# A change to a kernel

A Trainium2 kernel in raw Bass. Each change is traced through the code before it is run; then its result is given, and at the end why.

## The inputs

The reference program's inputs, by name, type and shape:

~~~text
L0_attn_x: float32 [4, 512, 128]
L0_attn_WQ: float32 [128, 128]
L0_attn_WK: float32 [128, 128]
L0_attn_WV: float32 [128, 128]
L0_attn_WO: float32 [128, 128]
L0_ffn_Wr: float32 [128, 8]
L0_ffn_W1: float32 [8, 128, 512]
L0_ffn_b1: float32 [8, 512]
L0_ffn_W2: float32 [8, 512, 128]
L0_ffn_b2: float32 [8, 128]
L1_attn_ln1_g: float32 [128]
L1_attn_ln1_b: float32 [128]
L1_attn_Wq: float32 [128, 1024]
L1_attn_bq: float32 [1024]
L1_attn_Wk: float32 [128, 1024]
L1_attn_bk: float32 [1024]
L1_attn_Wv: float32 [128, 1024]
L1_attn_bv: float32 [1024]
L1_attn_Wg: float32 [128, 1024]
L1_attn_bg: float32 [1024]
L1_attn_decay_logit: float32 [16]
L1_attn_Wo: float32 [1024, 128]
L1_attn_bo: float32 [128]
L1_attn_ln2_g: float32 [128]
L1_attn_ln2_b: float32 [128]
L1_attn_W1: float32 [128, 512]
L1_attn_b1: float32 [512]
L1_attn_W2: float32 [512, 128]
L1_attn_b2: float32 [128]
L1_ffn_w1_w: float32 [512, 128]
L1_ffn_w1_s: float32 [512]
L1_ffn_w2_w: float32 [512, 128]
L1_ffn_w2_s: float32 [512]
L1_ffn_h1_w: float32 [512, 512]
L1_ffn_h1_s: float32 [512]
L1_ffn_h2_w: float32 [512, 512]
L1_ffn_h2_s: float32 [512]
L1_ffn_w3_w: float32 [128, 512]
L1_ffn_w3_s: float32 [128]
~~~

## The kernel

This version passes the check below. Parts that the changes do not touch are left out, as marked.

~~~python
from contextlib import ExitStack
import concourse.bass as bass
from concourse import mybir
ALU = mybir.AluOpType
ACT = mybir.ActivationFunctionType
AXX = mybir.AxisListType.X
F32 = mybir.dt.float32
F32R = mybir.dt.float32r
BF16 = mybir.dt.bfloat16
U32 = mybir.dt.uint32
P = 128
NB = 4
TB = 4
SEQ = TB * P
NT = NB * TB
H = 16
DK = P // H
NG = 4
E = 8
TOPK = 2
CAP = int(NB * SEQ * 1.25 / E)
SLOTS = TOPK * CAP
ST = SLOTS // P
HALF = SLOTS // 2
FF = 4
LF = 8
EPS = 1e-5
DUMP = E * SLOTS
NEG = -1e30
NM = 2 * NG
MXU = (0, 1, 3, 5)
OU = (2, 4, 6, 7)
ROWN = [(2, (0, 1)), (3, (0, 1)), (2, (2, 3)), (3, (2, 3)), (1, (0, 1, 2, 3)), (0, (0, 1, 2, 3))]
RSU = 1 + len(ROWN)
KC = [(0,), (1,), (2, 3)]
NK = len(KC)
OFF = [sum(SEQ - i * P for i in range(j)) for j in range(TB + 1)]
N_CONST = 4 * P + 16 + 2 * NT + 8 + 3
TURN2_AT = 5
COLS = [("ln1_g", 1), ("ln1_b", 1), ("ln2_g", 1), ("ln2_b", 1), ("bq", LF), ("bk", LF), ("bv", LF), ("bg", LF),
        ("decay_logit", LF), ("b1", FF), ("w1_s", FF), ("w2_s", FF), ("h1_s", FF), ("h2_s", FF), ("eb1", E * FF)]
COL = {}
# ... lines 43 to 46 left out
N_COLS = _at
ROWS = ["bo", "b2", "w3_s"] + [f"eb2_{e}" for e in range(E)]
ROW = {n: i for i, n in enumerate(ROWS)}
def TURN(b):
    return b * 3 + 3 if isinstance(b, int) and b == NB - 1 else b * 3 + 4
def VAR(b):
    return b * 4 + 4 if isinstance(b, int) and b == NB - 1 else b * 4 + 6
def build(nc, d):
    ctx = ExitStack()
    with ctx:
        def sb(name, shape, dt=F32):
            return ctx.enter_context(nc.sbuf_tensor(name, shape, dt))
        def sem(name):
            return ctx.enter_context(nc.semaphore(name))
        ps = ctx.enter_context(nc.psum_tensor("ps", [P, 8, 512], F32))
        X = sb("X", [P, NT, P])
# ... lines 63 to 67 left out
        slot_base = const[:, 4 * P:4 * P + 16]
# ... lines 69 to 75 left out
        trib = sb("trib", [P, P], BF16)
        onesb = sb("onesb", [P, P], BF16)
# ... lines 78 to 83 left out
        WQS = sb("WQS", [P, H, 4, DK])
        WKS = sb("WKS", [P, H, 4, DK])
        xnT = sb("xnT", [P, NB * SEQ])
        V = sb("V", [P, TB * H, 32])
        rq = sb("rq", [P, SEQ], F32R)
        rk = sb("rk", [P, SEQ], F32R)
        QS = sb("QS", [P, 2, SEQ], F32R)
        KS = sb("KS", [P, 2, SEQ], F32R)
        QM = sb("QM", [P, 2, SEQ], F32R)
        KP = sb("KP", [P, 2, 4, SEQ], F32R)
        mx = sb("mx", [P, TB, 4])
        MX = sb("MX", [P, TB, 4, 32], F32R)
        PTflat = sb("PT", [P, 4 * TB * SEQ])[:, :]
        PT = PTflat[:, 0:4 * OFF[TB]].rearrange("p (i n) -> p i n", i=4)
        rden = sb("rden", [P, TB * 4])
        O = sb("O", [P, TB, P])
        VR = sb("VR", [P, NT, P])
        OG = sb("OG", [P, SEQ])
        OT = sb("OT", [P, SEQ])
# ... lines 103 to 112 left out
        xn2T = sb("xn2T", [P, SEQ])
        lg = sb("lg", [P, TB, E])
        top = sb("top", [P, TB, 8])
        topi = sb("topi", [P, TB, 8], U32)
        topf = sb("topf", [P, 8])
        oh = sb("oh", [P, 8, 8])
        ohb = sb("ohb", [P, 8, 8], BF16)
        seen = sb("seen", [P, TB + 1, 16])
        seenb = sb("seenb", [P, TB, 16], BF16)
        rank = sb("rank", [P, 8, 8])
        sel = sb("sel", [P, 8, 8])
        keep = sb("keep", [P, 8])
        pos = sb("pos", [P, 8])
        pos2 = sb("pos2", [P, 8])
        posS = sb("posS", [P, 8], U32)
        posG = sb("posG", [P, 2 * NT], U32)
# ... lines 129 to 131 left out
        wts = sb("wts", [P, 2 * NT])
# ... lines 133 to 136 left out
        XS = PTflat[:, 2 * _w:2 * _w + _x].rearrange("p (s j n) -> p s j n", s=2, j=ST)
        XST = PTflat[:, 2 * _w + _x:2 * _w + 2 * _x].rearrange("p (s n) -> p s n", s=2)
        HT = sb("HT", [P, 2, FF, SLOTS])
        HTflat = HT[:, :, :, :].rearrange("p s f n -> p (s f n)")
        YS = zero[:, :].rearrange("p (s j n) -> p s j n", s=2, n=P)
        G = HTflat[:, 0:2 * NT * P].rearrange("p (n c) -> p n c", c=P)
# ... lines 143 to 162 left out
        xp = O[:, :, :]
# ... lines 164 to 169 left out
        xs_dram = nc.dram_tensor("xs_dram", [DUMP + TOPK * NB * SEQ, P], F32, kind="Internal").ap()
        ys_dram = nc.dram_tensor("ys_dram", [DUMP, P], F32, kind="Internal").ap()
# ... lines 172 to 175 left out
        setup = sem("setup")
# ... lines 177 to 191 left out
        oh_done, dl_done, ex_done, pos_done = sem("oh_done"), sem("dl_done"), sem("ex_done"), sem("pos_done")
        zeroed, scattered = sem("zeroed"), sem("scattered")
        ew_in = [sem(f"ew_in{s}") for s in range(2)]
        xs_in = [sem(f"xs_in{s}") for s in range(2)]
        xt_full, xt_done = sem("xt_full"), sem("xt_done")
        h_full, h_done = sem("h_full"), sem("h_done")
        y_full, y_done = sem("y_full"), sem("y_done")
        ys_out = [sem(f"ys_out{s}") for s in range(2)]
        gathered, rows_here = sem("gathered"), sem("rows_here")
        lC = sem("lC")
        v_paced, g_paced = sem("v_paced"), sem("g_paced")
        varC, rsC, lnC = sem("varC"), sem("rsC"), sem("lnC")
        t_full, t_done = sem("t_full"), sem("t_done")
        qkvg = sem("qkvg")
        v_done, k_done, g_done, q_done = sem("v_done"), sem("k_done"), sem("g_done"), sem("q_done")
# ... lines 207 to 210 left out
        hid_full, hid_done = sem("hid_full"), sem("hid_done")
# ... lines 212 to 214 left out
        tp_bank = bank[7]
        def tiles(ap):
            return ap.rearrange("p (t n) -> p t n", n=P)
        block = ctx.enter_context(nc.Block())
# ... lines 219 to 243 left out
            def load_weights(x, s):
                sp.wait_ge(y_full, x + 1)
                sp.dma_start(W1[:, s, :], d["eW1"][bass.ts(x, P), :]).then_inc(ew_in[s], 16)
                sp.dma_start(W2[:, s, :, :], d["eW2"][bass.ts(x, FF * P), :]
                             .rearrange("(f p) n -> p f n", p=P)).then_inc(ew_in[s], 16)
            def load_rows(x, s):
                sp.wait_ge(xt_full, x + 1)
                sp.dma_start(XS[:, s, :, :], xs_dram[bass.ts(x, SLOTS), :]
                             .rearrange("(j p) n -> p j n", p=P)).then_inc(xs_in[s], 16)
            def send(x, s):
                sp.wait_ge(y_done, x + 2)
                sp.dma_start(ys_dram[bass.ts(x, SLOTS), :].rearrange("(j p) n -> p j n", p=P),
                             YS[:, s, :, :]).then_inc(ys_out[s], 16)
# ... lines 257 to 275 left out
        def _(g):
            g.memset(zero[:, :], 0.0).then_inc(setup, 1)
            g.memset(mhalf[:, :], -0.5).then_inc(setup, 1)
            g.memset(V[:, :, :], 0.0).then_inc(setup, 1)
            g.memset(WQS[:, :, 3:4, :], 0.0).then_inc(setup, 1)
            g.memset(WKS[:, :, 3:4, :], 0.0).then_inc(setup, 1)
            g.memset(onesb[:, :], 1.0).then_inc(setup, 1)
            g.memset(seen[:, TB, :], 0.0).then_inc(setup, 1)
            g.wait_ge(setup, 7)
            def first_rsqrt(i, c):
                g.wait_ge(var0, i + 1)
                g.tensor_tensor(rstd0[:, c], veps0[:, c], mhalf[:, c], ALU.pow).then_inc(rs0, 1)
            first_rsqrt(0, slice(0, TB))
            g.wait_ge(w0_in, 80)
            for c in range(3):
                g.tensor_copy(WQS[:, :, c, :], wq[:, :].rearrange("p (h k) -> p h k", k=DK)).then_inc(setup, 1)
                g.tensor_copy(WKS[:, :, c, :], wk[:, :].rearrange("p (h k) -> p h k", k=DK)).then_inc(setup, 1)
            g.wait_ge(setup, 13)
            first_rsqrt(1, slice(TB, NT))
            g.memset(V[:, :, DK:DK + 1], 1.0).then_inc(setup, 1)
            g.wait_ge(setup, 14)
            def rsqrt(seen_sem, done_sem, value):
                g.wait_ge(seen_sem, value)
                g.tensor_tensor(rstd[:, :], veps[:, :], mhalf[:, 0:4], ALU.pow).then_inc(done_sem, 1)
            def scatter(b):
                g.wait_ge(pos_done, b + 1)
                g.sem_inc(g_paced, 1)
                for t in range(TB):
                    for k in range(TOPK):
                        g.indirect_dma_start(
                            out=xs_dram, out_offset=bass.IndirectOffsetOnAxis(ap=posS[:, 2 * t + k:2 * t + k + 1], axis=0),
                            in_=xn[:, t, :], in_offset=None).then_inc(scattered, 16)
            g.wait_ge(zeroed, 64)
            with g.Fori(0, NB) as b:
# ... lines 310 to 312 left out
            g.wait_ge(ys_out[1], 16 * E // 2)
            def gather(b):
                for i in range(2 * TB):
                    c = b * 2 * TB + i
                    g.indirect_dma_start(
                        out=G[:, c, :], out_offset=None, in_=ys_dram,
                        in_offset=bass.IndirectOffsetOnAxis(ap=posG[:, c:c + 1], axis=0)).then_inc(gathered, 16)
            def gather_end(b):
                g.wait_ge(gathered, 16 * 2 * TB * (b + 1))
                g.sem_inc(rows_here, 1)
            def add_bo(c):
                g.wait_ge(u_in, c + 1)
                g.tensor_tensor(ubo[:, :, :], u[:, :, :],
                                rows[:, ROW["bo"]:ROW["bo"] + 1, :].to_broadcast([P, TB, P]), ALU.add).then_inc(ubo_done, 1)
            def add_b2(c):
                g.wait_ge(rx_in, c + 1)
                g.tensor_tensor(rx[:, :, :], rx[:, :, :],
                                rows[:, ROW["b2"]:ROW["b2"] + 1, :].to_broadcast([P, TB, P]), ALU.add).then_inc(rx_done, 1)
            gather(0)
            gather_end(0)
            rsqrt(varC, rsC, 1)
            rsqrt(varC, rsC, 2)
            add_bo(0)
            gather(1)
            gather_end(1)
            rsqrt(varC, rsC, 3)
# ... lines 339 to 345 left out
            gather_end(3)
            def layer1(b, attn, prep):
                rsqrt(varC, rsC, VAR(b))
                if attn:
                    rsqrt(varC, rsC, VAR(b) + 1)
                    add_b2(b + 1)
                if prep:
                    rsqrt(varC, rsC, VAR(b) + 2)
                    rsqrt(varC, rsC, VAR(b) + 3)
                    add_bo(b + 2)
# ... lines 356 to 360 left out
        def _(act):
# ... lines 362 to 367 left out
            def keep_turned(b):
                act.wait_ge(tp0, b + 1)
                act.activation(xnT[:, b * SEQ:(b + 1) * SEQ], bank[4 + b % 2], ACT.Copy).then_inc(tc0, 1)
                act.wait_ge(vp0, b + 1)
                act.activation(VR[:, b * TB:(b + 1) * TB, :], tiles(bank[6 + b % 2]), ACT.Copy).then_inc(vc0, 1)
            def round_parts(b, g):
                slot = (g * RSU) % 2
                act.wait_ge(rs_full, b * NG * RSU + g * RSU + 1)
                act.activation(rq[:, :], ps[:, 2 * slot, :], ACT.Identity).then_inc(parts, 1)
                act.activation(rk[:, :], ps[:, 2 * slot + 1, :], ACT.Identity, bias=k_one).then_inc(parts, 1)
            def pad(b, g, i):
                act.wait_ge(rs_free, b * NG * RSU + g * RSU + 3)
                q = slice(32 * i, 32 * i + 32)
                act.activation(KP[q, g % 2, i, :], KS[q, g % 2, :], ACT.Identity).then_inc(padded, 1)
            def gate_exp(tb):
                act.wait_ge(dl_done, tb + 1)
                act.activation(ex[:, :], dl[:, :], ACT.Exp).then_inc(ex_done, 1)
            def store_sums(b, g):
                act.wait_ge(pv_done, b * 2 * NG + 2 * g + 4)
                act.activation(OG[:, :], bank[6], ACT.Identity).then_inc(og_done, 1)
# ... lines 388 to 424 left out
            with act.Fori(0, E // 2) as it:
                for s in range(2):
                    x = it * 2 + s
                    for f in range(FF):
                        act.wait_ge(h_full, x * FF + f + 1)
                        act.activation(HT[:, s, f, :].rearrange("p (a n) -> p a n", a=2),
                                       ps[:, 2 * (f % 2):2 * (f % 2) + 2, 0:HALF], ACT.Gelu,
                                       bias=cols[:, bass.ds(x * FF + (COL["eb1"] + f), 1)]).then_inc(h_done, 1)
            def col(name, f=0):
                return cols[:, COL[name] + f:COL[name] + f + 1]
            def turned(n, dst, **kw):
                act.wait_ge(t_full, n)
                act.activation(dst, bank[4], ACT.Identity, **kw).then_inc(t_done, 1)
            def attn_in(n):
                turned(n, aT[:, :], scale=col("ln1_g"), bias=col("ln1_b"))
            def ffn_in(n):
                turned(n, aT2, scale=col("ln2_g"), bias=col("ln2_b"))
            def vg(c, f):
                if f >= 2:
                    act.wait_ge(k_done, c * LF + f - 1)
                    act.wait_ge(q_done, c * LF + f - 1)
                act.wait_ge(qkvg, c * 4 * LF + 4 * f + 1)
                act.activation(vs[:, f % 2, :], bank[0], ACT.Identity, bias=col("bv", f)).then_inc(v_done, 1)
                act.wait_ge(qkvg, c * 4 * LF + 4 * f + 3)
                act.activation(gs[:, f % 2, :], bank[2], ACT.Sigmoid, bias=col("bg", f)).then_inc(g_done, 1)
            def layer1(b, attn, prep):
                def hidden(n, dst, **kw):
                    act.wait_ge(hid_full, b * 12 + n + 1)
                    act.activation(dst, bank[6 + n % 2], ACT.Gelu, **kw).then_inc(hid_done, 1)
                if attn:
                    vg(b + 1, 0)
                for f in range(FF):
                    hidden(f, hA[:, f, :], bias=col("b1", f))
                if attn:
                    for f in range(1, TURN2_AT):
                        vg(b + 1, f)
                turned(TURN(b), aT2)
                if attn:
                    for f in range(TURN2_AT, LF):
                        vg(b + 1, f)
                for f in range(FF):
                    act.wait_ge(a_full, b * 2 * FF + 2 * f + 1)
                    if f >= 2:
                        act.wait_ge(a_done, b * FF + f - 1)
                    act.activation(sl[:, f % 2, :], bank[f % 2], ACT.Silu, scale=col("w1_s", f)).then_inc(sl_done, 1)
                for f in range(FF):
                    hidden(4 + f, hB[:, f, :], scale=col("h1_s", f))
                if attn:
                    ffn_in(TURN(b) + 1)
                for f in range(FF):
                    hidden(8 + f, hA[:, f, :], scale=col("h2_s", f))
                if prep:
                    attn_in(TURN(b) + 2)
            attn_in(1)
            for f in range(LF):
                vg(0, f)
            attn_in(2)
            ffn_in(3)
            with act.Fori(0, NB - 2) as b:
                layer1(b, True, True)
            layer1(NB - 2, True, False)
            layer1(NB - 1, False, False)
        @block.vector
        def _(v):
# ... lines 489 to 498 left out
                def __init__(self, s, n, it):
                    self.s, self.n, self.it, self.k = s, n, it, 0
                def __call__(self, ins):
                    self.k += 1
                    ins.then_inc(self.s, 1)
                    v.wait_ge(self.s, self.it * self.n + self.k)
            def ln_stats(src, link, var_s):
                v.sem_inc(v_paced, 1)
                for t in range(TB):
                    ins = v.bn_stats(stats[:, t, :], src(t))
                link(ins)
                v.sem_inc(v_paced, 1)
                for t in range(TB):
                    ins = v.bn_aggr(mv[:, t, :], stats[:, t, :])
                link(ins)
                v.tensor_scalar(veps[:, :], mv[:, :, 1], EPS, None, ALU.add).then_inc(var_s, 1)
            def ln_apply(src, dst, rs_s, value, done):
                v.wait_ge(rs_s, value)
                for t in range(TB):
                    ins = v.tensor_scalar(dst(t), src(t), mv[:, t, 0:1], rstd[:, t:t + 1], ALU.subtract, ALU.mult)
                ins.then_inc(done, 1)
            def layernorm(src, dst, link, var_s, rs_s, value, done):
                ln_stats(src, link, var_s)
                ln_apply(src, dst, rs_s, value, done)
# ... lines 523 to 526 left out
            def first_norm(b):
                dst = (xn, O)[b % 2]
                v.wait_ge(rs0, min(b, 1) + 1)
                if b >= 2:
                    v.wait_ge(tp0, b - 1)
                for t in range(b * TB, (b + 1) * TB):
                    ins = v.tensor_scalar(dst[:, t % TB, :], X[:, t, :], mv0[:, t, 0:1], rstd0[:, t:t + 1],
                                          ALU.subtract, ALU.mult)
                ins.then_inc(xn0, 1)
            for ts in (range(0, TB), range(TB, NT)):
# ... lines 537 to 548 left out
                for t in ts:
                    ins = v.bn_aggr(mv0[:, t, :], stats0[:, t, :])
                o0(ins)
                c = slice(ts[0], ts[-1] + 1)
                v.tensor_scalar(veps0[:, c], mv0[:, c, 1], EPS, None, ALU.add).then_inc(var0, 1)
            NLA = 2 * NG
            NLT = 22
            def make_parts(b, g):
                u0 = g * RSU
                slot = u0 % 2
                v.wait_ge(parts, b * 2 * NG + 2 * g + 2)
                v.scalar_tensor_tensor(out=QS[:, g % 2, :], in0=rq[:, :].bitcast(F32), scalar=q_part,
                                       in1=ps[:, 2 * slot, :], op0=ALU.mult, op1=ALU.add)
                v.scalar_tensor_tensor(out=KS[:, g % 2, :], in0=rk[:, :].bitcast(F32), scalar=k_part,
                                       in1=ps[:, 2 * slot + 1, :], op0=ALU.mult, op1=ALU.add).then_inc(rs_free, 1)
            def row_max(b, g, n):
                t, heads = ROWN[n]
                use = g * RSU + 1 + n
                slot = use % 2
                v.wait_ge(rs_full, b * NG * RSU + use + 1)
                if len(heads) == 2:
                    scores = ps[:, 2 * slot:2 * slot + 2, 0:(t + 1) * P]
                else:
                    scores = ps[:, 2 * slot:2 * slot + 2, :].rearrange("p a n -> p (a n)")[:, 0:4 * (t + 1) * P]
                    scores = scores.rearrange("p (i n) -> p i n", i=4)
                v.tensor_reduce(mx[:, t, heads[0]:heads[-1] + 1], scores, AXX, ALU.max).then_inc(rs_free, 1)
            def minus_max(b, g, link):
                v.wait_ge(rs_free, b * NG * RSU + (g + 1) * RSU + 2)
                link(v.tensor_scalar(MX[:, :, :, 24], mx[:, :, :], -1.0, None, ALU.mult))
                v.scalar_tensor_tensor(out=MX[:, :, :, 25], in0=mx[:, :, :], scalar=-1.0,
                                       in1=MX[:, :, :, 24].bitcast(F32), op0=ALU.mult,
                                       op1=ALU.subtract).then_inc(mx_done, 1)
            def add_max(b, g):
                v.wait_ge(m_full, b * NM + MXU[g] + 1)
                v.tensor_tensor(QM[:, g % 2, :], QS[:, g % 2, :].bitcast(F32), tp_bank, ALU.add).then_inc(m_done, 1)
            def attention(b, tail, following):
                link = Order(lA, NLA, b)
                def normalise(g):
                    v.wait_ge(m_full, b * NM + OU[g] + 1)
                    o = tp_bank.rearrange("p (t i k) -> p t i k", t=TB, i=4)
                    rd = rden[:, :].rearrange("p (t i) -> p t i", t=TB)
                    link(v.reciprocal(rd, o[:, :, :, DK]))
                    for t in range(TB):
                        ins = v.tensor_tensor(
                            O[:, t, g * 32:(g + 1) * 32].rearrange("p (i k) -> p i k", k=DK), o[:, t, :, 0:DK],
                            rd[:, t, :].rearrange("p (i a) -> p i a", a=1).to_broadcast([P, 4, DK]), ALU.mult)
                    ins.then_inc(m_done, 1)
# ... lines 596 to 614 left out
            TAIL_AT = {(0, -1): ("turn",), (0, 3): ("stats",), (1, -1): ("norm", "turn2"), (1, 3): ("choose",), (2, -1): ("place",)}
            def tail_of(b):
                link = Order(lT, NLT, b)
                def xt(t):
                    return X[:, bass.ds(b * TB + t, 1), :].rearrange("p a n -> p (a n)")
                def piece(name):
                    parts_of[name]()
                def turn():
                    v.wait_ge(e_full, b * 5 + 1)
                    v.tensor_copy(OT[:, :], tp_bank).then_inc(e_done, 1)
                def stats_():
                    v.wait_ge(e_full, b * 5 + 2)
                    xb = X[:, bass.ts(b, TB), :]
                    v.tensor_tensor(xb, tiles(tp_bank), xb, ALU.add).then_inc(e_done, 1)
                    v.wait_ge(e_done, b * 5 + 2)
                    ln_stats(xt, link, varA)
                def norm():
                    v.wait_ge(scattered, b * 16 * TOPK * TB)
                    ln_apply(xt, lambda t: xn[:, t, :], rsA, b + 1, xnA)
                def turn2():
                    v.wait_ge(e_full, b * 5 + 3)
                    v.tensor_copy(xn2T[:, :], tp_bank).then_inc(e_done, 1)
                def choose():
                    v.wait_ge(e_full, b * 5 + 4)
                    v.tensor_copy(lg[:, :, :], tp_bank[:, 0:TB * E].rearrange("p (t e) -> p t e", e=E)).then_inc(e_done, 1)
                    v.wait_ge(e_done, b * 5 + 4)
                    v.sem_inc(v_paced, 1)
# ... lines 642 to 648 left out
                    v.tensor_tensor(dl[:, :], top[:, :, 1], top[:, :, 0], ALU.subtract).then_inc(dl_done, 1)
                    link(v.tensor_copy(topf[:, :].rearrange("p (t k) -> p t k", k=2), topi[:, :, 0:2]))
                    link(v.tensor_tensor(oh[:, :, :],
                                         iota8.rearrange("p (a e) -> p a e", a=1).to_broadcast([P, 8, 8]),
                                         topf[:, :].rearrange("p (n a) -> p n a", a=1).to_broadcast([P, 8, 8]),
                                         ALU.is_equal))
                    ohv = oh[:, :, :].rearrange("p (t k) e -> p t (k e)", k=2)
                    v.tensor_copy(ohb[:, :, :], oh[:, :, :])
                    link(v.tensor_copy(seen[:, 0, :], seen[:, TB, :]))
                    for t in range(TB):
                        link(v.tensor_tensor(seen[:, t + 1, :], seen[:, t, :], ohv[:, t, :], ALU.add))
                    v.tensor_copy(seenb[:, :, :], seen[:, 0:TB, :]).then_inc(oh_done, 1)
                def place():
                    v.wait_ge(e_full, b * 5 + 5)
                    link(v.tensor_copy(rank[:, :, :], tp_bank[:, 0:64].rearrange("p (n e) -> p n e", e=8)))
                    link(v.scalar_tensor_tensor(out=sel[:, :, :], in0=rank[:, :, :], scalar=float(CAP),
                                                in1=oh[:, :, :], op0=ALU.is_le, op1=ALU.mult))
                    link(v.tensor_reduce(keep[:, :], sel[:, :, :], AXX, ALU.add))
                    rv = rank[:, :, :].rearrange("p (t k) e -> p t (k e)", k=2)
                    link(v.tensor_tensor(rv, rv, slot_base.rearrange("p (a n) -> p a n", a=1).to_broadcast([P, TB, 16]), ALU.add))
                    link(v.tensor_tensor(rank[:, :, :], rank[:, :, :], oh[:, :, :], ALU.mult))
                    link(v.tensor_reduce(pos[:, :], rank[:, :, :], AXX, ALU.add))
                    db = dump_row[:, bass.ts(b, 2 * TB)]
                    v.tensor_tensor(posG[:, bass.ts(b, 2 * TB)], pos[:, :], keep[:, :], ALU.mult)
                    link(v.tensor_tensor(pos2[:, :], pos[:, :], db, ALU.subtract))
                    link(v.tensor_tensor(pos2[:, :], pos2[:, :], keep[:, :], ALU.mult))
                    v.tensor_tensor(posS[:, :], pos2[:, :], db, ALU.add).then_inc(pos_done, 1)
                    v.wait_ge(ex_done, b + 1)
                    link(v.tensor_scalar(w1t[:, :], ex[:, :], 1.0, None, ALU.add))
                    link(v.reciprocal(w1t[:, :], w1t[:, :]))
                    wb = wts[:, bass.ts(b, 2 * TB)].rearrange("p (t k) -> p t k", k=2)
                    kb = keep[:, :].rearrange("p (t k) -> p t k", k=2)
                    v.tensor_tensor(wb[:, :, 0], w1t[:, :], kb[:, :, 0], ALU.mult)
                    link(v.tensor_tensor(w1t[:, :], w1t[:, :], ex[:, :], ALU.mult))
                    v.tensor_tensor(wb[:, :, 1], w1t[:, :], kb[:, :, 1], ALU.mult).then_inc(e_done, 1)
                    assert link.k == NLT, link.k
                parts_of = {"turn": turn, "stats": stats_, "norm": norm, "turn2": turn2, "choose": choose, "place": place}
# ... lines 686 to 702 left out
            def store_rows(x, s):
                v.wait_ge(xt_full, x + 3)
                v.tensor_copy(XST[:, s, 0:512], bank[6])
                v.tensor_copy(XST[:, s, 512:SLOTS], bank[7][:, 0:P]).then_inc(xt_done, 1)
            def add_b2(x, s, n):
                v.wait_ge(y_full, x + 3)
                v.wait_ge(ys_out[s], n * 16)
                b2 = rows[:, bass.ds(x + ROW["eb2_0"], 1), :]
                v.tensor_tensor(YS[:, s, 0:4, :], tiles(bank[4]), b2.to_broadcast([P, 4, P]), ALU.add)
                v.tensor_tensor(YS[:, s, 4:5, :], tiles(bank[5][:, 0:P]), b2, ALU.add).then_inc(y_done, 1)
            store_rows(0, 0)
            with v.Fori(0, E // 2 - 1) as it:
# ... lines 715 to 719 left out
            add_b2(E - 2, 0, E // 2 - 1)
            add_b2(E - 1, 1, E // 2 - 1)
            def prepare(c, ln, link):
                def tile_x(t):
                    return X[:, bass.ds(c * TB + t, 1), :].rearrange("p a n -> p (a n)")
                def combine():
                    v.wait_ge(rows_here, c + 1)
                    for k in range(2):
                        for t in range(TB):
                            xt = tile_x(t)
                            gt = G[:, bass.ds(c * 2 * TB + (2 * t + k), 1), :].rearrange("p a n -> p (a n)")
                            wt = wts[:, bass.ds(c * 2 * TB + (2 * t + k), 1)]
                            ins = v.scalar_tensor_tensor(out=xt, in0=gt, scalar=wt, in1=xt, op0=ALU.mult, op1=ALU.add)
                        link(ins)
                def stats1():
                    ln_stats(tile_x, link, varC)
                def apply1(first=isinstance(c, int) and c == 0):
                    if not first:
                        v.wait_ge(ubo_done, c)
                    ln_apply(tile_x, lambda t: u[:, t, :], rsC, ln + 1, u_in)
                def stats2():
                    v.wait_ge(u_in, c + 1)
                    ln_stats(lambda t: u[:, t, :], link, varC)
                def apply2():
                    ln_apply(lambda t: u[:, t, :], lambda t: xp[:, t, :], rsC, ln + 2, lnC)
                return [combine, stats1, apply1, stats2, apply2]
            def attend(c, f, link):
                fb = f % 2
                v.wait_ge(qkvg, c * 4 * LF + 4 * f + 2)
                v.wait_ge(v_done, c * LF + f + 1)
                v.scalar_tensor_tensor(out=kv[:, :], in0=bank[1], scalar=cols[:, COL["bk"] + f:COL["bk"] + f + 1],
                                       in1=vs[:, fb, :], op0=ALU.add, op1=ALU.mult).then_inc(k_done, 1)
                v.wait_ge(k_done, c * LF + f + 1)
                link(v.tensor_tensor_scan(st[:, fb, :], decay[:, f:f + 1].to_broadcast([P, SEQ]), kv[:, :], 0.0,
                                          ALU.mult, ALU.add))
                v.wait_ge(qkvg, c * 4 * LF + 4 * f + 4)
                v.wait_ge(g_done, c * LF + f + 1)
                v.scalar_tensor_tensor(out=qg[:, fb, :], in0=bank[3], scalar=cols[:, COL["bq"] + f:COL["bq"] + f + 1],
                                       in1=gs[:, fb, :], op0=ALU.add, op1=ALU.mult).then_inc(q_done, 1)
                v.wait_ge(q_done, c * LF + f + 1)
                v.scalar_tensor_tensor(out=oT[:, f, :], in0=qg[:, fb, :], scalar=0.125, in1=st[:, fb, :],
                                       op0=ALU.mult, op1=ALU.mult).then_inc(o_ready, 1)
            def residual(c, row, ln, link):
                v.wait_ge(row_full, row)
                v.wait_ge(ubo_done, c + 1)
                v.tensor_tensor(r[:, :, :], tiles(bank[5]), ubo[:, :, :], ALU.add).then_inc(row_done, 1)
                v.wait_ge(row_done, row)
                ln_stats(lambda t: r[:, t, :], link, varC)
                v.tensor_tensor(rx[:, :, :], r[:, :, :], X[:, bass.ts(c, TB), :], ALU.add).then_inc(rx_in, 1)
                ln_apply(lambda t: r[:, t, :], lambda t: xn[:, t, :], rsC, ln + 1, lnC)
            def layer1(b, attn, prep, link):
                xb = X[:, bass.ts(b, TB), :]
                def tile_x(t):
                    return X[:, bass.ds(b * TB + t, 1), :].rearrange("p a n -> p (a n)")
                def second():
                    v.wait_ge(row_full, b * 3 + 2)
                    v.wait_ge(rx_done, b + 1)
                    v.tensor_tensor(xb, tiles(bank[5]), rx[:, :, :], ALU.add).then_inc(row_done, 1)
                    v.wait_ge(row_done, b * 3 + 2)
                    ln_stats(tile_x, link, varC)
                def second_apply():
                    ln_apply(tile_x, lambda t: xn[:, t, :], rsC, VAR(b), lnC)
                if attn:
                    attend(b + 1, 0, link)
                    attend(b + 1, 1, link)
                second()
                if attn:
                    attend(b + 1, 2, link)
                second_apply()
                if attn:
                    for f in range(3, LF):
                        attend(b + 1, f, link)
                for f in range(FF):
                    v.wait_ge(a_full, b * 2 * FF + 2 * f + 2)
                    v.wait_ge(sl_done, b * FF + f + 1)
                    v.scalar_tensor_tensor(out=hA[:, f, :], in0=bank[2 + f % 2],
                                           scalar=cols[:, COL["w2_s"] + f:COL["w2_s"] + f + 1],
                                           in1=sl[:, f % 2, :], op0=ALU.mult, op1=ALU.mult).then_inc(a_done, 1)
                if attn:
                    residual(b + 1, b * 3 + 3, VAR(b), link)
                if prep:
                    for piece in prepare(b + 2, VAR(b) + 1, link):
                        piece()
                v.wait_ge(row_full, b * 3 + (4 if attn else 3))
                v.wait_ge(out_done, b * 16)
                v.tensor_tensor(yo[:, :, :], tiles(bank[5]),
                                rows[:, ROW["w3_s"]:ROW["w3_s"] + 1, :].to_broadcast([P, TB, P]),
                                ALU.mult).then_inc(row_done, 1)
                v.wait_ge(row_done, b * 3 + (4 if attn else 3))
                v.tensor_tensor(yo[:, :, :], yo[:, :, :], xb, ALU.add).then_inc(y_out, 1)
            link = Order(lP, 0, 0)
            for piece in prepare(0, 0, link):
                piece()
            pieces = prepare(1, 2, link)
            for f in range(LF):
                attend(0, f, link)
                if f >= 2 and pieces:
                    pieces.pop(0)()
            residual(0, 1, 4, link)
            NLC = LF + 2 + 2 + 2 + 4
            with v.Fori(0, NB - 2) as b:
                link = Order(lC, NLC, b)
                layer1(b, True, True, link)
                assert link.k == NLC, link.k
            link = Order(lE, 0, 0)
            layer1(NB - 2, True, False, link)
            layer1(NB - 1, False, False, link)
        @block.tensor
        def _(pe):
# ... lines 829 to 845 left out
            def tail_of(b):
                def piece(name):
                    if name == "turn":
                        for t in range(TB):
                            mm = pe.transpose(tp_bank[:, t * P:(t + 1) * P], O[:, t, :], ident)
                    elif name == "wo":
                        pe.wait_ge(e_done, b * 5 + 1)
                        for t in range(TB):
                            mm = pe.matmul(tp_bank[:, t * P:(t + 1) * P], OT[:, t * P:(t + 1) * P], wo[:, :],
                                           start=True, stop=True)
                    elif name == "turn2":
                        pe.wait_ge(xnA, b + 1)
                        for t in range(TB):
                            mm = pe.transpose(tp_bank[:, t * P:(t + 1) * P], xn[:, t, :], ident)
                    elif name == "logits":
                        pe.wait_ge(e_done, b * 5 + 3)
                        for t in range(TB):
                            mm = pe.matmul(tp_bank[:, t * E:(t + 1) * E], xn2T[:, t * P:(t + 1) * P], wr[:, :],
                                           start=True, stop=True)
                    else:
                        pe.wait_ge(oh_done, b + 1)
                        pe.wait_ge(e_done, b * 5 + 4)
                        for t in range(TB):
                            c = slice(t * 16, (t + 1) * 16)
                            pe.matmul(tp_bank[:, c], trib[:, :], ohb[:, 2 * t:2 * t + 2, :].rearrange("p k e -> p (k e)"),
                                      start=True, stop=False)
                            mm = pe.matmul(tp_bank[:, c], onesb[:, :], seenb[:, t, :], start=False, stop=True)
                    mm.then_inc(e_full, 1)
                return piece
            def slot_of(b, use):
                pe.wait_ge(rs_free, b * NG * RSU + use + 1)
                return use % 2
            def project(b, g):
                s = slot_of(b, g * RSU)
                x = xnT[:, bass.ts(b, SEQ)]
                pe.matmul(ps[:, 2 * s, :], WQS[:, 4 * g:4 * g + 4, :, :].rearrange("p h c k -> p (h c k)"), x,
                          start=True, stop=True)
                pe.matmul(ps[:, 2 * s + 1, :], WKS[:, 4 * g:4 * g + 4, :, :].rearrange("p h c k -> p (h c k)"), x,
                          start=True, stop=True).then_inc(rs_full, 1)
# ... lines 885 to 900 left out
                def claim(m, e):
                    pe.wait_ge(m_done, b * NM + m)
                    if tail:
                        pe.wait_ge(e_done, (b - 1) * 5 + e)
                def turn_max(g):
                    claim(MXU[g], (0, 2, 4, 5)[g])
                    pe.wait_ge(mx_done, b * NG + g + 1)
                    for t in range(TB):
                        mm = pe.transpose(tp_bank[:, t * P:(t + 1) * P],
                                          MX[:, t, :, :].rearrange("p i c -> p (i c)").bitcast(F32), ident)
                    mm.then_inc(m_full, 1)
                def key_scores(g, i, cs):
                    for c in cs:
                        n = (g * 4 + i) * NK + c
                        pe.wait_ge(exp_done, b * H * NK + n + 1)
                        for j in KC[c]:
                            at = OFF[j] - OFF[KC[c][0]]
                            pe.matmul(ps[:, 4 + n % 2, at:at + SEQ - j * P], KP[:, g % 2, i, j * P:(j + 1) * P],
                                      QM[:, g % 2, j * P:SEQ], start=True, stop=False)
                            mm = pe.matmul(ps[:, 4 + n % 2, at:at + P], identb[:, :], maskTb[:, :],
                                           start=False, stop=True)
                        mm.then_inc(ts_full, 1)
# ... lines 923 to 935 left out
                def turn_out(g):
                    claim(OU[g], (3, 5, 5, 5)[g])
                    pe.wait_ge(og_done, b * NG + g + 1)
                    for t in range(TB):
                        mm = pe.transpose(tp_bank[:, t * P:(t + 1) * P], OG[:, t * P:(t + 1) * P], ident)
                    mm.then_inc(m_full, 1)
                def piece(m, e, name):
                    if tail:
                        claim(m, e)
                        tail(name)
                def ahead(g):
                    return (b, g + 1) if g < NG - 1 else (b + 1, 0) if following else None
# ... lines 948 to 993 left out
            def turn_rows(x, s, n):
                pe.wait_ge(xs_in[s], n * 16)
                pe.wait_ge(xt_done, x + 1)
                for j in range(ST):
                    mm = pe.transpose(bank[6 + j // 4][:, (j % 4) * P:(j % 4 + 1) * P], XS[:, s, j, :], ident)
                mm.then_inc(xt_full, 1)
# ... lines 1000 to 1024 left out
            pe.wait_ge(y_done, E + 1)
            def turn(n, src):
                pe.wait_ge(lnC, n)
                pe.wait_ge(t_done, n - 1)
                for t in range(TB):
                    mm = pe.transpose(bank[4][:, t * P:(t + 1) * P], src[:, t, :], ident)
                mm.then_inc(t_full, 1)
            def to_rows(row, src, w, n):
                pe.wait_ge(row_done, row - 1)
                for t in range(TB):
                    for f in range(n):
                        mm = pe.matmul(bank[5][:, t * P:(t + 1) * P], src[:, f, t * P:(t + 1) * P], w[:, f, :],
                                       start=(f == 0), stop=(f == n - 1))
                mm.then_inc(row_full, 1)
            def project1(c, f):
                for m, (n, done) in enumerate((("Wv", v_done), ("Wk", k_done), ("Wg", g_done), ("Wq", q_done))):
                    pe.wait_ge(done, c * LF + f)
                    pe.matmul(bank[m], lw[n][:, f * P:(f + 1) * P], aT[:, :], start=True, stop=True).then_inc(qkvg, 1)
            def layer1(b, attn, prep):
                def hidden(n, products):
                    pe.wait_ge(hid_done, b * 12 + n)
                    for i, (w, x) in enumerate(products):
                        mm = pe.matmul(bank[6 + n % 2], w, x, start=(i == 0), stop=(i == len(products) - 1))
                    mm.then_inc(hid_full, 1)
                if attn:
                    pe.wait_ge(t_done, TURN(b) - 1)
                    project1(b + 1, 0)
                for f in range(FF):
                    hidden(f, [(lw1[:, f * P:(f + 1) * P], aT2)])
                if attn:
                    project1(b + 1, 1)
                pe.wait_ge(hid_done, b * 12 + 5)
                to_rows(b * 3 + 2, hA, lw2, FF)
                if attn:
                    for f in range(2, TURN2_AT):
                        project1(b + 1, f)
                turn(TURN(b), xn)
                if attn:
                    for f in range(TURN2_AT, LF):
                        project1(b + 1, f)
                pe.wait_ge(t_done, TURN(b))
                for f in range(FF):
                    if f >= 2:
                        pe.wait_ge(sl_done, b * FF + f - 1)
                        pe.wait_ge(a_done, b * FF + f - 1)
                    elif attn:
                        pe.wait_ge((v_done, k_done)[f], (b + 2) * LF)
                        pe.wait_ge((g_done, q_done)[f], (b + 2) * LF)
                    pe.matmul(bank[f % 2], fw1[:, f * P:(f + 1) * P], aT2, start=True, stop=True).then_inc(a_full, 1)
                    pe.matmul(bank[2 + f % 2], fw2[:, f * P:(f + 1) * P], aT2, start=True, stop=True).then_inc(a_full, 1)
                if attn:
                    pe.wait_ge(o_ready, (b + 2) * LF)
                    to_rows(b * 3 + 3, oT, lwo, LF)
                pe.wait_ge(a_done, b * FF + FF)
                for f in range(FF):
                    hidden(4 + f, [(fh1[:, c, f * P:(f + 1) * P], hA[:, c, :]) for c in range(FF)])
                if attn:
                    turn(TURN(b) + 1, xn)
                pe.wait_ge(hid_done, b * 12 + 9)
                for f in range(FF):
                    hidden(8 + f, [(fh2[:, c, f * P:(f + 1) * P], hB[:, c, :]) for c in range(FF)])
                if prep:
                    turn(TURN(b) + 2, xp)
                pe.wait_ge(hid_done, b * 12 + 13)
                to_rows(b * 3 + (4 if attn else 3), hA, fw3, FF)
            turn(1, xp)
            pe.wait_ge(t_done, 1)
            for f in range(LF):
                project1(0, f)
            turn(2, xp)
            pe.wait_ge(o_ready, LF)
            to_rows(1, oT, lwo, LF)
            turn(3, xn)
            pe.wait_ge(t_done, 3)
            with pe.Fori(0, NB - 2) as b:
                layer1(b, True, True)
            layer1(NB - 2, True, False)
            layer1(NB - 1, False, False)
def shape_constants():
    import numpy as np
# ... lines 1105 to 1127 left out
def kernel(**inputs):
# ... lines 1129 to 1151 left out
    d = {k[3:]: nc.dram_tensor(k, v.shape, mybir.dt.from_np(v.dtype), kind="ExternalInput").ap() for k, v in arrays.items()}
    d["out"] = nc.dram_tensor("out_dram", (NT * P, P), F32, kind="ExternalOutput").ap()
# ... lines 1154 to 1157 left out
~~~

## The check

Each version is built for the chip and then run in the instruction-level simulator with its race detector on. The run must end, and the outputs must be finite and agree with the reference within bounds. A version can fail by a data race, a semaphore race, a deadlock, NaN or inf, wrong values, a read of memory that it has not written, or a refusal by the build. The simulator fills memory that was never written with NaN and refuses most reads of bytes that still belong to an earlier tile.

## Change 1, to the kernel above

~~~diff
--- before.py
+++ after.py
@@ -197,6 +197,7 @@
         h_full, h_done = sem("h_full"), sem("h_done")
         y_full, y_done = sem("y_full"), sem("y_done")
         ys_out = [sem(f"ys_out{s}") for s in range(2)]
+        rows_in = [sem(f"rows_in{t}") for t in range(TB)]
         gathered, rows_here = sem("gathered"), sem("rows_here")
         lC = sem("lC")
         v_paced, g_paced = sem("v_paced"), sem("g_paced")
@@ -318,7 +319,7 @@
                         out=G[:, c, :], out_offset=None, in_=ys_dram,
                         in_offset=bass.IndirectOffsetOnAxis(ap=posG[:, c:c + 1], axis=0)).then_inc(gathered, 16)
             def gather_end(b):
-                g.wait_ge(gathered, 16 * 2 * TB * (b + 1))
+                g.wait_ge(gathered, 16 * 2 * TB * b)
                 g.sem_inc(rows_here, 1)
             def add_bo(c):
                 g.wait_ge(u_in, c + 1)
@@ -328,8 +329,11 @@
                 g.wait_ge(rx_in, c + 1)
                 g.tensor_tensor(rx[:, :, :], rx[:, :, :],
                                 rows[:, ROW["b2"]:ROW["b2"] + 1, :].to_broadcast([P, TB, P]), ALU.add).then_inc(rx_done, 1)
-            gather(0)
-            gather_end(0)
+            for t in range(TB):
+                for c in (2 * t, 2 * t + 1):
+                    g.indirect_dma_start(
+                        out=G[:, c, :], out_offset=None, in_=ys_dram,
+                        in_offset=bass.IndirectOffsetOnAxis(ap=posG[:, c:c + 1], axis=0)).then_inc(rows_in[t], 16)
             rsqrt(varC, rsC, 1)
             rsqrt(varC, rsC, 2)
             add_bo(0)
@@ -451,8 +455,6 @@
                 def hidden(n, dst, **kw):
                     act.wait_ge(hid_full, b * 12 + n + 1)
                     act.activation(dst, bank[6 + n % 2], ACT.Gelu, **kw).then_inc(hid_done, 1)
-                if attn:
-                    vg(b + 1, 0)
                 for f in range(FF):
                     hidden(f, hA[:, f, :], bias=col("b1", f))
                 if attn:
@@ -475,10 +477,12 @@
                     hidden(8 + f, hA[:, f, :], scale=col("h2_s", f))
                 if prep:
                     attn_in(TURN(b) + 2)
+                    vg(b + 2, 0)
             attn_in(1)
             for f in range(LF):
                 vg(0, f)
             attn_in(2)
+            vg(1, 0)
             ffn_in(3)
             with act.Fori(0, NB - 2) as b:
                 layer1(b, True, True)
@@ -723,7 +727,7 @@
                 def tile_x(t):
                     return X[:, bass.ds(c * TB + t, 1), :].rearrange("p a n -> p (a n)")
                 def combine():
-                    v.wait_ge(rows_here, c + 1)
+                    v.wait_ge(rows_here, c)
                     for k in range(2):
                         for t in range(TB):
                             xt = tile_x(t)
@@ -780,7 +784,6 @@
                 def second_apply():
                     ln_apply(tile_x, lambda t: xn[:, t, :], rsC, VAR(b), lnC)
                 if attn:
-                    attend(b + 1, 0, link)
                     attend(b + 1, 1, link)
                 second()
                 if attn:
@@ -807,15 +810,26 @@
                                 ALU.mult).then_inc(row_done, 1)
                 v.wait_ge(row_done, b * 3 + (4 if attn else 3))
                 v.tensor_tensor(yo[:, :, :], yo[:, :, :], xb, ALU.add).then_inc(y_out, 1)
+                if prep:
+                    attend(b + 2, 0, link)
             link = Order(lP, 0, 0)
-            for piece in prepare(0, 0, link):
+            for t in range(TB):
+                v.wait_ge(rows_in[t], 32)
+                for k in range(2):
+                    c = 2 * t + k
+                    link(v.scalar_tensor_tensor(out=X[:, t, :], in0=G[:, c, :], scalar=wts[:, c:c + 1],
+                                                in1=X[:, t, :], op0=ALU.mult, op1=ALU.add))
+            for piece in prepare(0, 0, link)[1:]:
                 piece()
             pieces = prepare(1, 2, link)
             for f in range(LF):
                 attend(0, f, link)
-                if f >= 2 and pieces:
+                if f in (3, 5):
                     pieces.pop(0)()
+            for piece in pieces:
+                piece()
             residual(0, 1, 4, link)
+            attend(1, 0, link)
             NLC = LF + 2 + 2 + 2 + 4
             with v.Fori(0, NB - 2) as b:
                 link = Order(lC, NLC, b)
@@ -1046,9 +1060,7 @@
                     for i, (w, x) in enumerate(products):
                         mm = pe.matmul(bank[6 + n % 2], w, x, start=(i == 0), stop=(i == len(products) - 1))
                     mm.then_inc(hid_full, 1)
-                if attn:
-                    pe.wait_ge(t_done, TURN(b) - 1)
-                    project1(b + 1, 0)
+                pe.wait_ge(t_done, TURN(b) - (2 if prep or not attn else 1))
                 for f in range(FF):
                     hidden(f, [(lw1[:, f * P:(f + 1) * P], aT2)])
                 if attn:
@@ -1087,15 +1099,19 @@
                     turn(TURN(b) + 2, xp)
                 pe.wait_ge(hid_done, b * 12 + 13)
                 to_rows(b * 3 + (4 if attn else 3), hA, fw3, FF)
+                if prep:
+                    pe.wait_ge(t_done, TURN(b) + 2)
+                    project1(b + 2, 0)
             turn(1, xp)
             pe.wait_ge(t_done, 1)
             for f in range(LF):
                 project1(0, f)
-            turn(2, xp)
             pe.wait_ge(o_ready, LF)
             to_rows(1, oT, lwo, LF)
+            turn(2, xp)
+            pe.wait_ge(t_done, 2)
+            project1(1, 0)
             turn(3, xn)
-            pe.wait_ge(t_done, 3)
             with pe.Fori(0, NB - 2) as b:
                 layer1(b, True, True)
             layer1(NB - 2, True, False)
~~~

### Trace

1. The hunks, in order.
- `rows_in`: four new semaphores, one per tile of batch 0.
- `gather_end(b)`: the wait on `gathered` falls from 128(b+1) to 128b.
- `gather(0)`/`gather_end(0)` become eight indirect DMAs into `G[:, 0..7]`, two per `rows_in[t]`.
- ACT: `vg(b+1, 0)` leaves the head of `layer1`. It reappears as `vg(b + 2, 0)` at the tail under `prep`, and as `vg(1, 0)` between `attn_in(2)` and `ffn_in(3)`.
- Vector: `combine` waits for `rows_here` ≥ c; `attend(…, 0)` moves to the previous layer's tail; batch 0 is combined tile by tile; the prologue pieces are respaced.
- PE: `project1(b+1, 0)` moves to the tail. The wait at the head of `layer1` becomes `TURN(b) - (2 if prep or not attn else 1)`. `turn(2)` moves behind `to_rows(1)`, `project1(1, 0)` is added, and `pe.wait_ge(t_done, 3)` after `turn(3)` goes away.

2. Gather counts. Batch 0 no longer adds to `gathered`, so after `gather(1)` the total is 8·16 = 128, and `gather_end(1)` waits for 128·1. For b=3 the total is 384 = 128·3. `rows_here` is now first raised by `gather_end(1)`, to 1; `combine` for c=1 waits for 1, and for c=3 it waits for 3. Some calls lie in lines left out, but every printed pair is shifted by exactly one batch. Counts agree.

3. Batch 0's rows. Could the vector engine read `G[:, 2t]` early? Each `rows_in[t]` gets 16 from each of two DMAs, and `v.wait_ge(rows_in[t], 32)` needs both full increments. The Trainium skill's DMA page says that only the full count means all data landed; 32 is the full total, and no third DMA uses that semaphore. `wts[:, c:c + 1]` is a [P,1] scalar as in `combine`, and each update of `X[:, t, :]` goes through `link`, which waits. Then `prepare(0, 0, link)[1:]` skips only `combine`. Closed.

4. Prologue order on vector. Attends 0..3, `combine(1)`, attends 4 and 5, `stats1` (varC 3), attends 6 and 7, then `apply1`, `stats2` (varC 4), `apply2` (lnC 2), then `residual(0, 1, 4)` (varC 5, lnC 3). The order of the `varC` increments is what it was, so the numbered `rsqrt` calls still match. `apply1` waits for `ubo_done` ≥ 1 from `add_bo(0)`, which precedes `gather(1)` on GpSimd. `apply2(1)` writes `xp`, read by `turn(1)`: `attend(0, 0)` waits for `qkvg`, which comes after that turn on PE. No cycle shows.

5. Prologue on PE. `to_rows(1)` follows `pe.wait_ge(o_ready, LF)`; `turn(2)` waits for `lnC` 2 and `t_done` 1; then `t_done` 2 and `project1(1, 0)`. `attn_in(2)` rewrites `aT` after `t_full` 2, behind all of `project1(0, *)`. `vg(1, 0)` rewrites `vs[:, 0]` and `gs[:, 0]`, last read by `attend(0, 6)`; PE's wait for `o_ready` 8 precedes the `qkvg` increments that release it. Closed by that wait.

6. Tail `project1(b + 2, 0)`. Banks 0..3 were last used by the `fw1`/`fw2` products. Their readers are Silu and the `hA` product; PE has passed `pe.wait_ge(a_done, b * FF + FF)`, and each `a_done` follows its `sl_done`. `aT` is covered by `pe.wait_ge(t_done, TURN(b) + 2)`. Vector's `attend(b + 2, 0)` rewrites `oT[:, 0]` after `residual` saw the row product's `row_full`. Banks and buffers are safe.

7. Link count in the loop. Attend links: seven in the body plus one at the tail, 8 = LF. `combine` gives 2 and four `ln_stats` give 8. The total is 18, and NLC = 8+2+2+2+4 = 18. The assertion holds.

8. Now the wait at the head of `layer1` on PE. What does `hidden(f, [(lw1[...], aT2)])` need? `aT2` as written by the latest `ffn_in`. Within the loop, `TURN(b) = 3b + 4`, and the layer makes turns 3b+4 (plain into `aT2`), 3b+5 (`ffn_in`) and 3b+6 (`attn_in`). At the head of layer b+1, the `ffn_in` is therefore turn 3b+5 = TURN(b+1) − 2. For b=1: TURN = 7, needed 5, waited 5; moreover PE already waited for 6 at the tail of layer 0. Good for b=1.

9. First trip, b=0. The prologue makes turn 1 (`attn_in`), turn 2 (`attn_in`) and turn 3 (`ffn_in(3)`), so the needed value is `t_done` ≥ 3, that is TURN(0) − 1. The new wait has `prep` true: 4 − 2 = 2. That value was already reached at `pe.wait_ge(t_done, 2)` before `project1(1, 0)`. The removed line `pe.wait_ge(t_done, 3)` was the other guard, and the old head wait `TURN(b) - 1` = 3 was a second one; both are gone.

10. Does anything else order it? `t_done` carries no initial offset: the wait for 1 after `turn(1)` means one activation finished. After `turn(3)` issues its transposes and raises `t_full` to 3, PE goes to `layer1(0)`, passes `t_done` ≥ 2, and reaches `hidden(0, …)`, whose only wait is `pe.wait_ge(hid_done, b * 12 + n)` = 0. The matmul then reads `aT2`. ACT's `ffn_in(3)` waits for `t_full` 3, then `act.activation(dst, bank[4], ACT.Identity, ...)` writes `aT2` with `t_done` 3. PE has no wait on that increment before hidden 0. The write and the read run on two engines, both released by the end of `turn(3)`, and nothing orders them. Finding: a read-after-write race on `aT2`.

11. Last trips. b=2 (`attn`, no `prep`): TURN 10, waits for 9; its `ffn_in` was turn 8, fine. b=3: TURN(3) = 12, waits for 10 while `ffn_in` was turn 11. There PE has waited for `hid_done` 12·2+13, whose last increments come from ACT's `hidden(8 + f)`, behind `ffn_in(TURN(b) + 1)` on ACT's FIFO queue. That head is covered; only b=0 is exposed.

12. Weighing. All new gather, row and projection accesses close, and no deadlock appears. The fault at b=0 is structural: the wait is one turn short, so the race exists on every schedule. The consequence could also be stale or unwritten bytes in `aT2` (its definition is left out), giving wrong values or NaN, but the race detector should report the unordered pair first. Forecast: failure by a data race between `ffn_in(3)` and the first `hidden` matmul.

Verdict before the run: it fails with a data race (chance of passing: 4 in 100).

### Result

The version failed with a data race.

~~~text
RaceCondition: Single-core race (core 0)
WRITE(xn2T) without proper synchronization with prior op READ(xn2T) which is PE instruction #1914, but this WRITE is only synchronized with PE instructions through #1912.
Prior Instruction I-5675 :  PE Matmult wait:S[hid_done]>=R[PE_tmp_5672] out=[dt.float32@ps_set+3584:[[4096, 128], [1, 512]]] in=[dt.float32@xn2T_set:[[512, 128], [1, 512]], dt.float32@lw1_set+128:[[512, 128], [1, 128]]] start_tensor_calc=True stop_tensor_calc=True tile_size=(128, 128) tile_position=(0, 0)  update:S[hid_full]++1
Current Instruction I-1238 : ACT Activation wait:S[t_full]>=3 out=[dt.float32@xn2T_set:[[512, 128], [1, 512]]] in=[dt.float32@ps_set+2048:[[4096, 128], [1, 512]], dt.float32@cols_set+3:[[96, 128], [1, 1]], dt.float32@cols_set+2:[[96, 128], [1, 1]], 0] func=ActivationFunctionType.Identity  update:S[t_done]++1
~~~

## Trying a fix

Step 10 found it: PE #1914, the first hidden matmul, reads `xn2T` (`aT2`), while the ACT write waiting for `t_full` 3 is `ffn_in(3)`. Step 9 names the removed wait for `t_done` 3. The prologue must supply it; later trips are ordered already.

~~~diff
--- before.py
+++ after.py
@@ -1113,4 +1113,5 @@
             project1(1, 0)
             turn(3, xn)
+            pe.wait_ge(t_done, 3)
             with pe.Fori(0, NB - 2) as b:
                 layer1(b, True, True)
~~~

The wait puts the `ffn_in(3)` write before hidden 0. It cannot close a cycle: `project1(1, 0)` and `turn(3, xn)` are already issued, so ACT can finish `vg(1, 0)` and then `ffn_in(3)`. Layer 1 is covered by `t_done` 6, layer 2 by 9, and layer 3 by `hid_done` 37. The remaining risk is a second fault in the moved gathers or tail projections; their printed counts agree. Chance of passing: 89 in 100.

The patched version passed the check.

The run confirms that the restored wait closes the race and that nothing printed behind it fails; the patched version was not run on a chip. The patch cures the fault and costs no part of the change but one deleted line. The wait at the head of `layer1` could be mended instead. "PE #1914, the first hidden matmul" is false: `lw1_set+128` and bank 7 make it the second, f = 1.

## Why change 1 failed

The rule is in the code: before the first product reads `aT2`, PE must have waited for the `t_done` increment of the activation that writes it, or for a later increment that implies it, as `hid_done` 37 does at b=3. Before the change, two waits for 3 gave that order: `pe.wait_ge(t_done, 3)` after `turn(3, xn)` and `TURN(b) - 1` at b=0.

A chip would be harmed (not run). The Trainium skill's architecture page says that engines synchronise only through semaphores and that unsynchronised access to the same memory is a real hazard. PE could use old router-phase `xn2T` contents, written by `turn2`, for batch 0's FFN.

The trace in hindsight. The trace's forecast was right. Step 9 decided it, finding a needed value of 3 against "4 − 2 = 2"; step 10 showed that nothing else orders the two engines.

The result settles step 12's doubt over "stale or unwritten bytes": the buffer is `xn2T`, which `turn2` had already written, so stale. Step 10 followed hidden 0, while the message names the second product. The preset on `hid_done` is not printed, but the waits for 5 after four products and 13 after twelve imply one. Step 2 rested partly on left-out gather calls. The patched version passed, which agrees with step 11: the later trips needed no further wait.

To carry over. When a semaphore wait at a loop head is loosened or a wait before the loop is removed, recompute for the first trip which numbered increment belongs to the writer of each buffer read next: the prologue's order of turns can differ from the loop's.
